# A change to a kernel

A Trainium2 kernel in Tile. Each change is traced through the code before it is run; then its result is given, and at the end why.

## The inputs

From the reference program:

~~~python
kernel_name = 'mk_adj_resnorm_d2_adj_512_56dca3'
def setup_inputs(seed: int = 0):
    np.random.seed(seed)
    _w = jnp.asarray
    def _rec_inputs():
        import jax
        import jax.numpy as jnp
        _gk = jax.random.key(seed)
        x = -0.0003929 + 0.9999 * jax.random.normal(jax.random.fold_in(_gk, 1), (64, 256, 512), jnp.float32)
        _a = jax.random.bernoulli(jax.random.fold_in(_gk, 2), 0.03125, (64, 256, 256))
        _a = jnp.logical_or(_a, jnp.swapaxes(_a, -1, -2))
        _a = jnp.logical_or(_a, jnp.eye(256, dtype=bool))
        _af = _a.astype(jnp.float32)
        _af = _af * jax.random.uniform(jax.random.fold_in(_gk, 3), (64, 256, 256), jnp.float32, 0.05, 1)
        adj = _af
        return x, adj
    x, adj = _rec_inputs()
    def _L0_gnn_setup():
        import jax, jax.numpy as jnp
        import numpy as np
        EPS = 1e-06
        key = jax.random.key(seed)
        k1, k2, k3 = jax.random.split(key, 3)
        B, N, F, O = (8, 4096, 512, 512)
        x = jax.random.normal(k1, (B, N, F), dtype=jnp.float32)
        adj = jax.random.uniform(k2, (B, N, N), dtype=jnp.float32)
        W = jax.random.normal(k3, (O, 2 * F), dtype=jnp.float32) * (1.0 / np.sqrt(2 * F))
        return {'x': x, 'adj': adj, 'W': W}
    _L0_gnn_all = _L0_gnn_setup()
    _L0_gnn_in = {k: v for k, v in _L0_gnn_all.items() if k in ('W', )}
    del _L0_gnn_all
    def _L1_gnn_setup():
        import jax, jax.numpy as jnp
        import numpy as np
        EMBED_DIM = 512
        NUM_HEADS = 8
        HEAD_DIM = EMBED_DIM // NUM_HEADS
        SCALE = HEAD_DIM ** (-0.5)
        B, S = (16, 1024)
        key = jax.random.key(seed)
        ks = jax.random.split(key, 12)
        init = lambda k, shape: jax.random.normal(k, shape, dtype=jnp.float32) * EMBED_DIM ** (-0.5)
        return {'x': jax.random.normal(ks[0], (B, S, EMBED_DIM), dtype=jnp.float32), 'adj_matrix': jax.random.uniform(ks[1], (B, S, S), dtype=jnp.float32), 'bond_matrix': jax.random.uniform(ks[2], (B, S, S), dtype=jnp.float32), 'Wq': init(ks[3], (EMBED_DIM, EMBED_DIM)), 'bq': jnp.zeros((EMBED_DIM,), jnp.float32), 'Wk': init(ks[4], (EMBED_DIM, EMBED_DIM)), 'bk': jnp.zeros((EMBED_DIM,), jnp.float32), 'Wv': init(ks[5], (EMBED_DIM, EMBED_DIM)), 'bv': jnp.zeros((EMBED_DIM,), jnp.float32), 'Wo': init(ks[6], (EMBED_DIM, EMBED_DIM)), 'bo': jnp.zeros((EMBED_DIM,), jnp.float32), 'seq_len': S}
    _L1_gnn_all = _L1_gnn_setup()
    _L1_gnn_in = {k: v for k, v in _L1_gnn_all.items() if k in ('Wq', 'bq', 'Wk', 'bk', 'Wv', 'bv', 'Wo', 'bo', )}
    del _L1_gnn_all
    return {
        "x": x,
        "adj": adj,
        "L0_gnn_W": _L0_gnn_in["W"],
        "L1_gnn_Wq": _L1_gnn_in["Wq"],
        "L1_gnn_bq": _L1_gnn_in["bq"],
        "L1_gnn_Wk": _L1_gnn_in["Wk"],
        "L1_gnn_bk": _L1_gnn_in["bk"],
        "L1_gnn_Wv": _L1_gnn_in["Wv"],
        "L1_gnn_bv": _L1_gnn_in["bv"],
        "L1_gnn_Wo": _L1_gnn_in["Wo"],
        "L1_gnn_bo": _L1_gnn_in["bo"],
    }
~~~

## The kernel

This version passes the check below.

~~~python
from contextlib import ExitStack
import concourse.bass as bass
import concourse.tile as tile
from concourse import mybir
from concourse._compat import with_exitstack
F32 = mybir.dt.float32
AF = mybir.ActivationFunctionType
ALU = mybir.AluOpType
AX = mybir.AxisListType
P = 128
LN_EPS = 1e-5
DEG_EPS = 1e-6
@with_exitstack
def kernel_body(
    ctx: ExitStack,
    tc: tile.TileContext,
    x: bass.AP,
    adj: bass.AP,
    w0t: bass.AP,
    wqt: bass.AP,
    bq: bass.AP,
    wkt: bass.AP,
    bk: bass.AP,
    wvt: bass.AP,
    bv: bass.AP,
    wot: bass.AP,
    bo: bass.AP,
    out: bass.AP,
):
    nc = tc.nc
    B, N, F = x.shape
    H = 8
    D = F // H
    NT = N // P
    FC = F // P
    L = 32
    A = P // L
    QSCALE = 2.0 * D ** -0.5
    const = ctx.enter_context(tc.tile_pool(name="const", bufs=1))
    sb = ctx.enter_context(tc.tile_pool(name="sb", bufs=2))
    small = ctx.enter_context(tc.tile_pool(name="small", bufs=6))
    bounce = ctx.enter_context(tc.tile_pool(name="bounce", bufs=2, space=bass.MemoryType.DRAM))
    ps_sc = ctx.enter_context(tc.tile_pool(name="ps_sc", bufs=4, space=bass.MemoryType.PSUM))
    ps_mm = ctx.enter_context(tc.tile_pool(name="ps_mm", bufs=3, space=bass.MemoryType.PSUM))
    ps_pc = ctx.enter_context(tc.tile_pool(name="ps_pc", bufs=1, space=bass.MemoryType.PSUM))
    def token_rows(tile, dram, a):
        rows = dram.rearrange("(a t l) f -> a l t f", a=A, t=NT)
        return tile[a * L : (a + 1) * L], rows[a]
    xs, adjs, zxs = {}, {}, {}
    def load(b):
        if b >= B:
            return
        zxs[b] = sb.tile([P, A, NT, F // A], F32, tag="z", name=f"z_x_{b}", bufs=4)
        for a in range(A):
            nc.sync.dma_start(
                out=zxs[b][a * L : (a + 1) * L].rearrange("m b t k -> m (b t) k"),
                in_=x[b, :, a * P : (a + 1) * P].rearrange("(g m) k -> m g k", m=L),
            )
        adjs[b] = sb.tile([P, NT, N], F32, tag="adj", name=f"adj_{b}", bufs=5)
        xs[b] = sb.tile([P, NT, F], F32, tag="x", name=f"x_{b}", bufs=5)
        for tile_, dram in ((adjs[b], adj[b]), (xs[b], x[b])):
            for a in range(A):
                dst, src = token_rows(tile_, dram, a)
                nc.sync.dma_start(out=dst, in_=src)
    neg_half = const.tile([P, 1], F32, name="neg_half")
    nc.gpsimd.memset(neg_half, -0.5)
    load(0)
    w0 = const.tile([P, FC, 2, F], F32, name="w0")
    wq = const.tile([P, FC, F], F32, name="wq")
    wk = const.tile([P, FC, F], F32, name="wk")
    wv = const.tile([P, FC, F], F32, name="wv")
    wo = const.tile([P, FC, F], F32, name="wo")
    def load_mixed(dst, dram):
        mixed = dram.rearrange("(a c l) o -> a l c o", a=A, c=FC)
        for a in range(A):
            nc.scalar.dma_start(out=dst[a * L : (a + 1) * L], in_=mixed[a])
    load_mixed(w0[:, :, 1], w0t[F:])
    load_mixed(w0[:, :, 0], w0t[:F])
    for dst, dram in ((wq, wqt), (wk, wkt), (wv, wvt)):
        load_mixed(dst, dram)
    nc.scalar.dma_start(out=wo, in_=wot.rearrange("(c p) o -> p c o", p=P))
    bq_sb = const.tile([P, FC], F32, name="bq_sb")
    bk_sb = const.tile([P, FC], F32, name="bk_sb")
    nc.scalar.dma_start(out=bq_sb, in_=bq)
    nc.scalar.dma_start(out=bk_sb, in_=bk)
    bv_sb = const.tile([P, F], F32, name="bv_sb")
    bo_sb = const.tile([P, F], F32, name="bo_sb")
    nc.scalar.dma_start(out=bv_sb, in_=bv.to_broadcast([P, F]))
    nc.scalar.dma_start(out=bo_sb, in_=bo.to_broadcast([P, F]))
    nc.vector.tensor_scalar(bq_sb, bq_sb, QSCALE, None, ALU.mult)
    def layer_norm(dst, src, tag):
        stats = small.tile([P, 6], F32, tag="stats", name=f"stats_{tag}")
        nc.vector.bn_stats(stats, src)
        mv = small.tile([P, 2], F32, tag="mv", name=f"mv_{tag}")
        nc.vector.bn_aggr(mv, stats)
        ve = small.tile([P, 1], F32, tag="ve", name=f"ve_{tag}")
        nc.gpsimd.tensor_scalar(ve, mv[:, 1:2], LN_EPS, None, ALU.add)
        rstd = small.tile([P, 1], F32, tag="rstd", name=f"rstd_{tag}")
        nc.gpsimd.tensor_tensor(rstd, ve, neg_half, ALU.pow)
        nc.vector.tensor_scalar(dst, src, mv[:, 0:1], rstd, ALU.subtract, ALU.mult)
    def transposed(dst, src, tag):
        C = dst.shape[1]
        way = bounce.tile([NT * A, L, A * C * L], F32, tag=f"way{C}", name=f"way_{tag}")
        nc.sync.dma_start(out=way.rearrange("(t b) m k -> (b m) t k", t=NT), in_=src)
        z = sb.tile([P, NT, A, C * L], F32, tag="z", name=f"z_{tag}", bufs=4)
        for a in range(A):
            nc.sync.dma_start(
                out=z[a * L : (a + 1) * L].rearrange("m t b k -> m (t b) k"),
                in_=way[:, :, a * C * L : (a + 1) * C * L].rearrange("g m k -> m g k"),
            )
        nc.vector.transpose(
            dst.rearrange("p c t (b m) -> p (t b) c m", m=L),
            z.rearrange("p t b (c l) -> p (t b) c l", l=L),
        )
    def transposed_s(dst, src, tag):
        _, _, C, R, _ = dst.shape
        z = sb.tile([P, A, C, R, L], F32, tag="z", name=f"z_{tag}", bufs=4)
        nc.vector.transpose(
            z.rearrange("p a c r l -> p r (a c) l"), src.rearrange("p r (k l) -> p r k l", l=L)
        )
        way = bounce.tile([A, L, A, C * R * L], F32, tag="way_s", name=f"way_{tag}", bufs=4)
        nc.sync.dma_start(
            out=way.rearrange("b l a k -> (b l) (a k)"), in_=z.rearrange("p a c r l -> p (a c r l)")
        )
        for a in range(A):
            nc.sync.dma_start(
                out=dst[a * L : (a + 1) * L].rearrange("l b c r m -> l b (c r m)"),
                in_=way[:, :, a].rearrange("b l k -> l b k"),
            )
    xTs, aTs, ybs, x1Ts, qs, ks, vs, sTs, cTs, pcs = {}, {}, {}, {}, {}, {}, {}, {}, {}, {}
    def prepare(b):
        xTs[b] = sb.tile([P, FC, NT, P], F32, tag="xT", name=f"xT_{b}")
        z = zxs.pop(b)
        for t in range(NT):
            nc.vector.transpose(
                xTs[b][:, :, t].rearrange("p c (b m) -> p b c m", m=L),
                z[:, :, t].rearrange("p b (c l) -> p b c l", l=L),
            )
        deg = small.tile([P, NT], F32, tag="deg", name=f"deg_{b}")
        nc.vector.tensor_reduce(deg, adjs[b], AX.X, ALU.add)
        nc.vector.tensor_scalar(deg, deg, DEG_EPS, None, ALU.max)
        rdeg = small.tile([P, NT], F32, tag="rdeg", name=f"rdeg_{b}")
        nc.vector.reciprocal(rdeg, deg)
        an = sb.tile([P, NT, N], F32, tag="an", name=f"an_{b}")
        for t in range(NT):
            nc.vector.tensor_scalar(an[:, t], adjs[b][:, t], rdeg[:, t : t + 1], None, ALU.mult)
        aTs[b] = sb.tile([P, NT, NT, P], F32, tag="aT", name=f"aT_{b}")
        transposed(aTs[b], an, f"a_{b}")
    def neighbours(b):
        ybs[b] = sb.tile([P, NT, F], F32, tag="yb", name=f"yb_{b}")
        for t in range(NT):
            ps = ps_mm.tile([P, F], F32, tag="mm", name=f"py_{b}_{t}")
            for c in range(FC):
                nc.tensor.matmul(
                    ps, lhsT=xTs[b][:, c, t], rhs=w0[:, c, 1], start=(c == 0), stop=(c == FC - 1)
                )
            nc.scalar.copy(ybs[b][:, t], ps)
    def own(b):
        pos = []
        for t in range(NT):
            ps = ps_mm.tile([P, F], F32, tag="mm", name=f"po_{b}_{t}")
            for c in range(FC):
                nc.tensor.matmul(ps, lhsT=xTs[b][:, c, t], rhs=w0[:, c, 0], start=(c == 0), stop=False)
            pos.append(ps)
        del xTs[b]
        return pos
    def layer0(b, pos):
        aT, yb = aTs.pop(b), ybs.pop(b)
        x1 = xs[b]
        for t in range(NT):
            for j in range(NT):
                nc.tensor.matmul(
                    pos[t], lhsT=aT[:, j, t], rhs=yb[:, j], start=False, stop=(j == NT - 1)
                )
            h = sb.tile([P, F], F32, tag="h", name=f"h0_{b}_{t}", bufs=3)
            nc.vector.scalar_tensor_tensor(h, pos[t], 0.0, x1[:, t], ALU.max, ALU.add)
            layer_norm(x1[:, t], h, f"0_{b}_{t}")
        x1Ts[b] = sb.tile([P, FC, NT, P], F32, tag="x1T", name=f"x1T_{b}", bufs=1)
        transposed(x1Ts[b], x1, f"x1_{b}")
        for t in range(NT):
            nc.gpsimd.tensor_tensor(x1[:, t], x1[:, t], bo_sb, ALU.add)
    def queries_keys(b):
        qs[b] = sb.tile([P, FC, N], F32, tag="qT", name=f"qT_{b}")
        ks[b] = sb.tile([P, FC, N], F32, tag="kT", name=f"kT_{b}")
        x1T = x1Ts[b]
        for fc in range(FC):
            ps = ps_mm.tile([P, 2, N], F32, tag="mm", name=f"pq_{b}_{fc}")
            for j, w in enumerate((wq, wk)):
                for c in range(FC):
                    nc.tensor.matmul(
                        ps[:, j],
                        lhsT=w[:, c, fc * P : (fc + 1) * P],
                        rhs=x1T[:, c],
                        start=(c == 0),
                        stop=(c == FC - 1),
                    )
            for j, (dst, bias, scale) in enumerate(((qs[b], bq_sb, QSCALE), (ks[b], bk_sb, 1.0))):
                nc.scalar.activation(
                    dst[:, fc], ps[:, j], AF.Identity, bias=bias[:, fc : fc + 1], scale=scale
                )
    def values(b):
        vs[b] = sb.tile([P, NT, F], F32, tag="v", name=f"v_{b}")
        x1T = x1Ts.pop(b)
        for t in range(NT):
            ps = ps_mm.tile([P, F], F32, tag="mm", name=f"pv_{b}_{t}")
            for c in range(FC):
                nc.tensor.matmul(
                    ps, lhsT=x1T[:, c, t], rhs=wv[:, c], start=(c == 0), stop=(c == FC - 1)
                )
            nc.vector.tensor_tensor(vs[b][:, t], ps, bv_sb, ALU.add)
    def attend(b, hps):
        qT, kT, aj = qs[b], ks[b], adjs[b]
        scs = {
            (hp, j): ps_sc.tile([P, NT, N], F32, tag="sc", name=f"sc_{b}_{hp}_{j}")
            for hp in hps
            for j in range(2)
        }
        for hp in hps:
            for t in range(NT):
                for j in range(2):
                    d = slice(j * D, (j + 1) * D)
                    nc.tensor.matmul(
                        scs[hp, j][:, t],
                        lhsT=qT[d, hp, t * P : (t + 1) * P],
                        rhs=kT[d, hp].rearrange("d (t b m) -> d b t m", t=NT, m=L),
                        start=True,
                        stop=True,
                    )
        for hp in hps:
            s = sb.tile([P, 2, NT, N], F32, tag="s", name=f"s_{b}_{hp}", bufs=3)
            for j in range(2):
                nc.vector.tensor_tensor(s[:, j], scs[hp, j], aj, ALU.mult)
            nmax = small.tile([P, 2, NT], F32, tag="nmax", name=f"nmax_{b}_{hp}")
            nc.vector.tensor_reduce(nmax, s, AX.X, ALU.max, negate=True)
            total = small.tile([P, 2, NT], F32, tag="total", name=f"total_{b}_{hp}")
            for j in range(2):
                for t in range(NT):
                    nc.scalar.activation(
                        s[:, j, t],
                        s[:, j, t],
                        AF.Exp,
                        bias=nmax[:, j, t : t + 1],
                        accum_out=total[:, j, t : t + 1],
                    )
            rtotal = small.tile([P, 2, NT], F32, tag="rtotal", name=f"rtotal_{b}_{hp}")
            nc.vector.reciprocal(rtotal, total)
            for j in range(2):
                for t in range(NT):
                    nc.vector.tensor_scalar(
                        s[:, j, t], s[:, j, t], rtotal[:, j, t : t + 1], None, ALU.mult
                    )
            sTs[b, hp] = sb.tile([P, A, NT, 2 * NT, L], F32, tag="sT", name=f"sT_{b}_{hp}", bufs=4)
            transposed_s(sTs[b, hp], s.rearrange("p j t k -> p (j t) k"), f"s_{b}_{hp}")
    def context(b, hps):
        if b not in cTs:
            cTs[b] = sb.tile([P, FC, N], F32, tag="ctxT", name=f"ctxT_{b}")
        ps = ps_pc.tile([P, len(hps), N], F32, tag="pc", name=f"pc_{b}_{hps[0]}")
        for n, hp in enumerate(hps):
            sT = sTs.pop((b, hp))
            for c in range(NT):
                for j in range(2):
                    h = 2 * hp + j
                    nc.tensor.matmul(
                        ps[j * D : (j + 1) * D, n],
                        lhsT=vs[b][:, c, h * D : (h + 1) * D],
                        rhs=sT[:, :, c, j * NT : (j + 1) * NT].rearrange("p b t m -> p t b m"),
                        start=(c == 0),
                        stop=(c == NT - 1),
                    )
        nc.scalar.copy(cTs[b][:, hps[0] : hps[-1] + 1], ps)
    def project(b):
        cT, x1 = cTs.pop(b), xs.pop(b)
        o = sb.tile([P, NT, F], F32, tag="o", name=f"o_{b}")
        for t in range(NT):
            ps = ps_mm.tile([P, F], F32, tag="mm", name=f"po1_{b}_{t}")
            for c in range(FC):
                nc.tensor.matmul(
                    ps,
                    lhsT=cT[:, c, t * P : (t + 1) * P],
                    rhs=wo[:, c],
                    start=(c == 0),
                    stop=(c == FC - 1),
                )
            h = sb.tile([P, F], F32, tag="h", name=f"h1_{b}_{t}", bufs=3)
            nc.vector.tensor_tensor(h, ps, x1[:, t], ALU.add)
            layer_norm(o[:, t], h, f"1_{b}_{t}")
        for a in range(A):
            src, dst = token_rows(o, out[b], a)
            nc.sync.dma_start(out=dst, in_=src)
    FIRST, SECOND = (0, 1), (2, 3)
    def iteration(i):
        load(i + 4)
        if 0 <= i < B:
            attend(i, FIRST)
        if 0 <= i + 2 < B:
            neighbours(i + 2)
        if 0 <= i < B:
            attend(i, SECOND)
        if 0 <= i + 2 < B:
            layer0(i + 2, own(i + 2))
        if 0 <= i + 3 < B:
            prepare(i + 3)
        if 0 <= i - 1 < B:
            project(i - 1)
        if 0 <= i < B:
            context(i, FIRST)
        if 0 <= i + 1 < B:
            queries_keys(i + 1)
        if 0 <= i < B:
            context(i, SECOND)
            adjs.pop(i)
        if 0 <= i + 1 < B:
            values(i + 1)
    with tc.manual_schedule(engines={mybir.EngineType.PE}):
        for i in range(-3, B + 1):
            iteration(i)
def kernel(
    x, adj, L0_gnn_W, L1_gnn_Wq, L1_gnn_bq, L1_gnn_Wk, L1_gnn_bk, L1_gnn_Wv, L1_gnn_bv, L1_gnn_Wo, L1_gnn_bo
):
    import numpy as np
    import concourse.bacc as bacc
    from concourse.bass_utils import run_bass_kernel_spmd
    given = {
        "x": x,
        "adj": adj,
        "w0t": np.asarray(L0_gnn_W).T,
        "wqt": np.asarray(L1_gnn_Wq).T,
        "bq": np.asarray(L1_gnn_bq).reshape(-1, P).T,
        "wkt": np.asarray(L1_gnn_Wk).T,
        "bk": np.asarray(L1_gnn_bk).reshape(-1, P).T,
        "wvt": np.asarray(L1_gnn_Wv).T,
        "bv": np.asarray(L1_gnn_bv).reshape(1, -1),
        "wot": np.asarray(L1_gnn_Wo).T,
        "bo": np.asarray(L1_gnn_bo).reshape(1, -1),
    }
    nc = bacc.Bacc("TRN2", target_bir_lowering=False, num_devices=1)
    arrays, args = {}, []
    for name, a in given.items():
        a = np.ascontiguousarray(a)
        arrays[f"in_{name}_dram"] = a
        args.append(
            nc.dram_tensor(f"in_{name}_dram", a.shape, mybir.dt.from_np(a.dtype), kind="ExternalInput").ap()
        )
    out = nc.dram_tensor("out_dram", x.shape, F32, kind="ExternalOutput").ap()
    with tile.TileContext(nc) as tc:
        kernel_body(tc, *args, out)
    r = run_bass_kernel_spmd(nc, [arrays], core_ids=[0])
    return r.results[0]["out_dram"]
~~~

## The check

Each version is built for the chip and then run in the instruction-level simulator with its race detector on. The run must end, and the outputs must be finite and agree with the reference within bounds. A version can fail by a data race, a semaphore race, a deadlock, NaN or inf, wrong values, a read of memory that it has not written, or a refusal by the build. The simulator fills memory that was never written with NaN and refuses most reads of bytes that still belong to an earlier tile. Tile gives a tile its slot at its first write; tiles of one tag take their slots in the order in which the code first writes them, while other ready work may be reordered; a deadlock over slots is found when the kernel is built.

## Change 1, to the kernel above

~~~diff
--- before.py
+++ after.py
@@ -33,61 +33,96 @@
     D = F // H
     NT = N // P
     FC = F // P
+    G = F // 2
     L = 32
     A = P // L
     QSCALE = 2.0 * D ** -0.5
     const = ctx.enter_context(tc.tile_pool(name="const", bufs=1))
-    sb = ctx.enter_context(tc.tile_pool(name="sb", bufs=2))
+    sb = ctx.enter_context(tc.tile_pool(name="sb", bufs=1))
     small = ctx.enter_context(tc.tile_pool(name="small", bufs=6))
     bounce = ctx.enter_context(tc.tile_pool(name="bounce", bufs=2, space=bass.MemoryType.DRAM))
-    ps_sc = ctx.enter_context(tc.tile_pool(name="ps_sc", bufs=4, space=bass.MemoryType.PSUM))
-    ps_mm = ctx.enter_context(tc.tile_pool(name="ps_mm", bufs=3, space=bass.MemoryType.PSUM))
-    ps_pc = ctx.enter_context(tc.tile_pool(name="ps_pc", bufs=1, space=bass.MemoryType.PSUM))
+    banks = ctx.enter_context(tc.tile_pool(name="banks", bufs=8, space=bass.MemoryType.PSUM))
+    def bank(name):
+        return banks.tile([P, F], F32, tag="ps", name=name)
     def token_rows(tile, dram, a):
         rows = dram.rearrange("(a t l) f -> a l t f", a=A, t=NT)
         return tile[a * L : (a + 1) * L], rows[a]
     xs, adjs, zxs = {}, {}, {}
-    def load(b):
+    def load_turned(b):
         if b >= B:
             return
-        zxs[b] = sb.tile([P, A, NT, F // A], F32, tag="z", name=f"z_x_{b}", bufs=4)
+        zxs[b] = sb.tile([P, A, NT, F // A], F32, tag="z", name=f"z_x_{b}", bufs=3)
         for a in range(A):
             nc.sync.dma_start(
                 out=zxs[b][a * L : (a + 1) * L].rearrange("m b t k -> m (b t) k"),
                 in_=x[b, :, a * P : (a + 1) * P].rearrange("(g m) k -> m g k", m=L),
             )
-        adjs[b] = sb.tile([P, NT, N], F32, tag="adj", name=f"adj_{b}", bufs=5)
-        xs[b] = sb.tile([P, NT, F], F32, tag="x", name=f"x_{b}", bufs=5)
-        for tile_, dram in ((adjs[b], adj[b]), (xs[b], x[b])):
-            for a in range(A):
-                dst, src = token_rows(tile_, dram, a)
-                nc.sync.dma_start(out=dst, in_=src)
+    def load_rows(tiles, dram, b, tag):
+        if b >= B:
+            return
+        tiles[b] = sb.tile([P, NT, dram.shape[2]], F32, tag=tag, name=f"{tag}_{b}", bufs=4)
+        for a in range(A):
+            dst, src = token_rows(tiles[b], dram[b], a)
+            nc.sync.dma_start(out=dst, in_=src)
     neg_half = const.tile([P, 1], F32, name="neg_half")
     nc.gpsimd.memset(neg_half, -0.5)
-    load(0)
-    w0 = const.tile([P, FC, 2, F], F32, name="w0")
-    wq = const.tile([P, FC, F], F32, name="wq")
-    wk = const.tile([P, FC, F], F32, name="wk")
-    wv = const.tile([P, FC, F], F32, name="wv")
-    wo = const.tile([P, FC, F], F32, name="wo")
-    def load_mixed(dst, dram):
-        mixed = dram.rearrange("(a c l) o -> a l c o", a=A, c=FC)
-        for a in range(A):
-            nc.scalar.dma_start(out=dst[a * L : (a + 1) * L], in_=mixed[a])
-    load_mixed(w0[:, :, 1], w0t[F:])
-    load_mixed(w0[:, :, 0], w0t[:F])
-    for dst, dram in ((wq, wqt), (wk, wkt), (wv, wvt)):
-        load_mixed(dst, dram)
-    nc.scalar.dma_start(out=wo, in_=wot.rearrange("(c p) o -> p c o", p=P))
-    bq_sb = const.tile([P, FC], F32, name="bq_sb")
-    bk_sb = const.tile([P, FC], F32, name="bk_sb")
-    nc.scalar.dma_start(out=bq_sb, in_=bq)
-    nc.scalar.dma_start(out=bk_sb, in_=bk)
-    bv_sb = const.tile([P, F], F32, name="bv_sb")
+    B11, B21, B22, T1, T2, T3, T4 = range(7)
+    w0 = const.tile([P, 7, 2, 2, G], F32, name="w0")
+    wqk = const.tile([P, 7, 2, 2, G], F32, name="wqk")
+    wv = const.tile([P, 7, 2, G], F32, name="wv")
+    wo = const.tile([P, 7, 2, G], F32, name="wo")
+    def load_blocks(queue, dst, dram, swapped=False, natural=False):
+        for blk, kh, nh in ((B11, 0, 0), (T3, 0, 1), (B21, 1, 0), (B22, 1, 1)):
+            nh ^= swapped
+            cols = dram[:, nh * G : (nh + 1) * G]
+            if natural:
+                rows = cols.rearrange("(c p) o -> p c o", p=P)
+                queue.dma_start(out=dst(slice(None), blk), in_=rows[:, 2 * kh : 2 * kh + 2])
+                continue
+            rows = cols.rearrange("(a c l) o -> a l c o", a=A, c=FC)
+            for a in range(A):
+                queue.dma_start(
+                    out=dst(slice(a * L, (a + 1) * L), blk), in_=rows[a, :, 2 * kh : 2 * kh + 2]
+                )
+    def sum_blocks(engine, w):
+        for dst, a, b in ((T1, T3, B11), (T2, B22, T1), (T3, B22, T3), (T4, B21, T2)):
+            engine.tensor_tensor(w[:, dst], w[:, a], w[:, b], ALU.subtract)
+    load_turned(0)
+    load_blocks(nc.scalar, lambda p, k: w0[p, k, :, 1], w0t[F:])
+    load_blocks(nc.scalar, lambda p, k: w0[p, k, :, 0], w0t[:F])
+    load_rows(adjs, adj, 0, "adj")
+    load_rows(xs, x, 0, "x")
+    load_blocks(nc.scalar, lambda p, k: wqk[p, k, :, 0], wqt, swapped=True)
+    load_blocks(nc.scalar, lambda p, k: wqk[p, k, :, 1], wkt, swapped=True)
+    load_blocks(nc.scalar, lambda p, k: wv[p, k], wvt)
+    load_blocks(nc.scalar, lambda p, k: wo[p, k], wot, natural=True)
+    bqk = const.tile([P, 2, FC], F32, name="bqk")
+    nc.scalar.dma_start(out=bqk[:, 0], in_=bq)
+    nc.scalar.dma_start(out=bqk[:, 1], in_=bk)
+    bvT = const.tile([P, FC], F32, name="bvT")
+    nc.scalar.dma_start(out=bvT, in_=bv.rearrange("o (c p) -> p (o c)", p=P))
     bo_sb = const.tile([P, F], F32, name="bo_sb")
-    nc.scalar.dma_start(out=bv_sb, in_=bv.to_broadcast([P, F]))
     nc.scalar.dma_start(out=bo_sb, in_=bo.to_broadcast([P, F]))
-    nc.vector.tensor_scalar(bq_sb, bq_sb, QSCALE, None, ALU.mult)
+    sum_blocks(nc.vector, w0.rearrange("p k c m o -> p k (c m o)"))
+    nc.vector.tensor_scalar(bqk[:, 0], bqk[:, 0], QSCALE, None, ALU.mult)
+    for k in (B11, T3, B21, B22):
+        nc.vector.tensor_scalar(wqk[:, k, :, 0], wqk[:, k, :, 0], QSCALE, None, ALU.mult)
+    sum_blocks(nc.vector, wqk.rearrange("p k c m o -> p k (c m o)"))
+    sum_blocks(nc.gpsimd, wv.rearrange("p k c o -> p k (c o)"))
+    bv_all = sb.tile([P, FC, P], F32, tag="h", name="bv_all", bufs=3)
+    nc.vector.tensor_copy(bv_all, bvT.unsqueeze(2).to_broadcast([P, FC, P]))
+    ps = bank("p_bv")
+    for n, blocks in enumerate(((B11, B21), (T3, B22))):
+        for c in range(FC):
+            nc.tensor.matmul(
+                ps[:, n * G : (n + 1) * G],
+                lhsT=bv_all[:, c],
+                rhs=wo[:, blocks[c // 2], c % 2],
+                start=(c == 0),
+                stop=(c == FC - 1),
+            )
+    nc.vector.tensor_tensor(bo_sb, ps, bo_sb, ALU.add)
+    sum_blocks(nc.gpsimd, wo.rearrange("p k c o -> p k (c o)"))
     def layer_norm(dst, src, tag):
         stats = small.tile([P, 6], F32, tag="stats", name=f"stats_{tag}")
         nc.vector.bn_stats(stats, src)
@@ -102,7 +137,7 @@
         C = dst.shape[1]
         way = bounce.tile([NT * A, L, A * C * L], F32, tag=f"way{C}", name=f"way_{tag}")
         nc.sync.dma_start(out=way.rearrange("(t b) m k -> (b m) t k", t=NT), in_=src)
-        z = sb.tile([P, NT, A, C * L], F32, tag="z", name=f"z_{tag}", bufs=4)
+        z = sb.tile([P, NT, A, C * L], F32, tag="z", name=f"z_{tag}", bufs=3)
         for a in range(A):
             nc.sync.dma_start(
                 out=z[a * L : (a + 1) * L].rearrange("m t b k -> m (t b) k"),
@@ -114,7 +149,7 @@
         )
     def transposed_s(dst, src, tag):
         _, _, C, R, _ = dst.shape
-        z = sb.tile([P, A, C, R, L], F32, tag="z", name=f"z_{tag}", bufs=4)
+        z = sb.tile([P, A, C, R, L], F32, tag="z", name=f"z_{tag}", bufs=3)
         nc.vector.transpose(
             z.rearrange("p a c r l -> p r (a c) l"), src.rearrange("p r (k l) -> p r k l", l=L)
         )
@@ -127,102 +162,167 @@
                 out=dst[a * L : (a + 1) * L].rearrange("l b c r m -> l b (c r m)"),
                 in_=way[:, :, a].rearrange("b l k -> l b k"),
             )
-    xTs, aTs, ybs, x1Ts, qs, ks, vs, sTs, cTs, pcs = {}, {}, {}, {}, {}, {}, {}, {}, {}, {}
+    def token_sums(src, tag):
+        def block(t, kh):
+            return src[:, 2 * kh : 2 * kh + 2, t]
+        sums = sb.tile([P, 4, 2, P], F32, tag="sums", name=f"sums_{tag}", bufs=3)
+        s1, s2, s3, s4 = (sums[:, k] for k in range(4))
+        nc.gpsimd.tensor_tensor(s1, block(1, 0), block(1, 1), ALU.add)
+        nc.gpsimd.tensor_tensor(s2, s1, block(0, 0), ALU.subtract)
+        nc.gpsimd.tensor_tensor(s3, block(0, 0), block(1, 0), ALU.subtract)
+        nc.gpsimd.tensor_tensor(s4, block(0, 1), s2, ALU.subtract)
+        return {1: block(0, 0), 2: block(0, 1), 3: s4, 4: block(1, 1), 5: s1, 6: s2, 7: s3}
+    WEIGHTS = {1: B11, 2: B21, 3: B22, 4: T4, 5: T1, 6: T2, 7: T3}
+    def winograd(multiply, keep, part, psums):
+        pa, pb, pc = psums
+        def join(ps, t, n):
+            nc.vector.tensor_tensor(part(t, n), ps, part(t, n), ALU.add)
+        multiply(5, pc, True)
+        keep(pc, 1, 1)
+        yield
+        multiply(1, pa, True)
+        keep(pa, 0, 0)
+        yield
+        multiply(3, pc, False)
+        yield
+        multiply(6, pa, False)
+        keep(pa, 0, 1)
+        yield
+        join(pc, 0, 1)
+        multiply(2, pb, True)
+        join(pb, 0, 0)
+        yield
+        multiply(7, pa, False)
+        join(pa, 1, 1)
+        yield
+        multiply(4, pa, False)
+        keep(pa, 1, 0)
+        yield
+    def together(*works):
+        works = [w for w in works if w is not None]
+        while works:
+            works = [w for w in works if next(w, works) is not works]
+    xTs, aTs, x1Ts, qks, vs, sTs, cTs = {}, {}, {}, {}, {}, {}, {}
+    xSs, x1Ss, cSs = {}, {}, {}
     def prepare(b):
-        xTs[b] = sb.tile([P, FC, NT, P], F32, tag="xT", name=f"xT_{b}")
+        xT = sb.tile([P, FC, NT, P], F32, tag="xT", name=f"xT_{b}")
         z = zxs.pop(b)
         for t in range(NT):
             nc.vector.transpose(
-                xTs[b][:, :, t].rearrange("p c (b m) -> p b c m", m=L),
+                xT[:, :, t].rearrange("p c (b m) -> p b c m", m=L),
                 z[:, :, t].rearrange("p b (c l) -> p b c l", l=L),
             )
+        xSs[b] = token_sums(xT, f"x_{b}")
         deg = small.tile([P, NT], F32, tag="deg", name=f"deg_{b}")
         nc.vector.tensor_reduce(deg, adjs[b], AX.X, ALU.add)
         nc.vector.tensor_scalar(deg, deg, DEG_EPS, None, ALU.max)
         rdeg = small.tile([P, NT], F32, tag="rdeg", name=f"rdeg_{b}")
         nc.vector.reciprocal(rdeg, deg)
-        an = sb.tile([P, NT, N], F32, tag="an", name=f"an_{b}")
+        an = sb.tile([P, NT, N], F32, tag="h", name=f"an_{b}", bufs=3)
         for t in range(NT):
             nc.vector.tensor_scalar(an[:, t], adjs[b][:, t], rdeg[:, t : t + 1], None, ALU.mult)
         aTs[b] = sb.tile([P, NT, NT, P], F32, tag="aT", name=f"aT_{b}")
         transposed(aTs[b], an, f"a_{b}")
-    def neighbours(b):
-        ybs[b] = sb.tile([P, NT, F], F32, tag="yb", name=f"yb_{b}")
+    oys = {}
+    def project0(b):
+        left = xSs.pop(b)
+        oy = sb.tile([P, 2, NT, F], F32, tag="oy", name=f"oy_{b}")
+        oys[b] = oy
+        pc, pa, pb = (bank(f"p0{s}_{b}").rearrange("p (m o) -> p m o", m=2) for s in "cab")
+        def multiply(k, ps, start):
+            for c in range(2):
+                nc.tensor.matmul(
+                    ps,
+                    lhsT=left[k][:, c],
+                    rhs=w0[:, WEIGHTS[k], c],
+                    start=start and c == 0,
+                    stop=True,
+                    skip_group_check=True,
+                )
+        def part(t, n):
+            return oy[:, :, t, n * G : (n + 1) * G]
+        def keep(ps, t, n):
+            nc.scalar.copy(part(t, n), ps)
+        return winograd(multiply, keep, part, (pa, pb, pc))
+    def layer0(b):
+        aT, oy, x1 = aTs.pop(b), oys.pop(b), xs[b]
         for t in range(NT):
-            ps = ps_mm.tile([P, F], F32, tag="mm", name=f"py_{b}_{t}")
-            for c in range(FC):
-                nc.tensor.matmul(
-                    ps, lhsT=xTs[b][:, c, t], rhs=w0[:, c, 1], start=(c == 0), stop=(c == FC - 1)
-                )
-            nc.scalar.copy(ybs[b][:, t], ps)
-    def own(b):
-        pos = []
-        for t in range(NT):
-            ps = ps_mm.tile([P, F], F32, tag="mm", name=f"po_{b}_{t}")
-            for c in range(FC):
-                nc.tensor.matmul(ps, lhsT=xTs[b][:, c, t], rhs=w0[:, c, 0], start=(c == 0), stop=False)
-            pos.append(ps)
-        del xTs[b]
-        return pos
-    def layer0(b, pos):
-        aT, yb = aTs.pop(b), ybs.pop(b)
-        x1 = xs[b]
-        for t in range(NT):
+            ps = bank(f"pm_{b}_{t}")
             for j in range(NT):
                 nc.tensor.matmul(
-                    pos[t], lhsT=aT[:, j, t], rhs=yb[:, j], start=False, stop=(j == NT - 1)
+                    ps, lhsT=aT[:, j, t], rhs=oy[:, 1, j], start=(j == 0), stop=(j == NT - 1)
                 )
-            h = sb.tile([P, F], F32, tag="h", name=f"h0_{b}_{t}", bufs=3)
-            nc.vector.scalar_tensor_tensor(h, pos[t], 0.0, x1[:, t], ALU.max, ALU.add)
+            h = oy[:, 0, t]
+            nc.vector.tensor_tensor(h, ps, h, ALU.add)
+            nc.vector.scalar_tensor_tensor(h, h, 0.0, x1[:, t], ALU.max, ALU.add)
             layer_norm(x1[:, t], h, f"0_{b}_{t}")
-        x1Ts[b] = sb.tile([P, FC, NT, P], F32, tag="x1T", name=f"x1T_{b}", bufs=1)
-        transposed(x1Ts[b], x1, f"x1_{b}")
+        x1T = sb.tile([P, FC, NT, P], F32, tag="x1T", name=f"x1T_{b}")
+        transposed(x1T, x1, f"x1_{b}")
         for t in range(NT):
             nc.gpsimd.tensor_tensor(x1[:, t], x1[:, t], bo_sb, ALU.add)
+        x1Ss[b] = token_sums(x1T, f"x1_{b}")
     def queries_keys(b):
-        qs[b] = sb.tile([P, FC, N], F32, tag="qT", name=f"qT_{b}")
-        ks[b] = sb.tile([P, FC, N], F32, tag="kT", name=f"kT_{b}")
-        x1T = x1Ts[b]
-        for fc in range(FC):
-            ps = ps_mm.tile([P, 2, N], F32, tag="mm", name=f"pq_{b}_{fc}")
-            for j, w in enumerate((wq, wk)):
-                for c in range(FC):
-                    nc.tensor.matmul(
-                        ps[:, j],
-                        lhsT=w[:, c, fc * P : (fc + 1) * P],
-                        rhs=x1T[:, c],
-                        start=(c == 0),
-                        stop=(c == FC - 1),
+        left = x1Ss[b]
+        qk = sb.tile([P, 2, FC, N], F32, tag="qk", name=f"qk_{b}")
+        qks[b] = qk
+        pc, pa, pb = (bank(f"pq{s}_{b}").rearrange("p (m j q) -> p m j q", m=2, j=2) for s in "cab")
+        def multiply(k, ps, start):
+            for m in range(2):
+                for j in range(2):
+                    for c in range(2):
+                        nc.tensor.matmul(
+                            ps[:, m, j],
+                            lhsT=wqk[:, WEIGHTS[k], c, m, j * P : (j + 1) * P],
+                            rhs=left[k][:, c],
+                            start=start and m == j == c == 0,
+                            stop=True,
+                            skip_group_check=True,
+                        )
+        def part(t, n):
+            return qk[:, :, 2 * (1 - n) : 2 * (1 - n) + 2, t * P : (t + 1) * P]
+        def keep(ps, t, n):
+            for m in range(2):
+                for j in range(2):
+                    c = 2 * (1 - n) + j
+                    nc.scalar.activation(
+                        part(t, n)[:, m, j], ps[:, m, j], AF.Identity, bias=bqk[:, m, c : c + 1]
                     )
-            for j, (dst, bias, scale) in enumerate(((qs[b], bq_sb, QSCALE), (ks[b], bk_sb, 1.0))):
-                nc.scalar.activation(
-                    dst[:, fc], ps[:, j], AF.Identity, bias=bias[:, fc : fc + 1], scale=scale
+        return winograd(multiply, keep, part, (pa, pb, pc))
+    def thirds(what, b):
+        pc, pa, pb = (bank(f"{what}{s}_{b}")[:, :G] for s in "cab")
+        return pa, pb, pc
+    def right_weights(left, w):
+        def multiply(k, ps, start):
+            for c in range(2):
+                nc.tensor.matmul(
+                    ps,
+                    lhsT=left[k][:, c],
+                    rhs=w[:, WEIGHTS[k], c],
+                    start=start and c == 0,
+                    stop=True,
+                    skip_group_check=True,
                 )
+        return multiply
     def values(b):
-        vs[b] = sb.tile([P, NT, F], F32, tag="v", name=f"v_{b}")
-        x1T = x1Ts.pop(b)
-        for t in range(NT):
-            ps = ps_mm.tile([P, F], F32, tag="mm", name=f"pv_{b}_{t}")
-            for c in range(FC):
-                nc.tensor.matmul(
-                    ps, lhsT=x1T[:, c, t], rhs=wv[:, c], start=(c == 0), stop=(c == FC - 1)
-                )
-            nc.vector.tensor_tensor(vs[b][:, t], ps, bv_sb, ALU.add)
+        left = x1Ss.pop(b)
+        v = sb.tile([P, NT, F], F32, tag="v", name=f"v_{b}", bufs=2)
+        vs[b] = v
+        def part(t, n):
+            return v[:, t, n * G : (n + 1) * G]
+        def keep(ps, t, n):
+            nc.scalar.copy(part(t, n), ps)
+        return winograd(right_weights(left, wv), keep, part, thirds("pv", b))
     def attend(b, hps):
-        qT, kT, aj = qs[b], ks[b], adjs[b]
-        scs = {
-            (hp, j): ps_sc.tile([P, NT, N], F32, tag="sc", name=f"sc_{b}_{hp}_{j}")
-            for hp in hps
-            for j in range(2)
-        }
+        qk, aj = qks[b], adjs[b]
+        scs = {(hp, j): bank(f"sc_{b}_{hp}_{j}").rearrange("p (t k) -> p t k", t=NT) for hp in hps for j in range(2)}
         for hp in hps:
             for t in range(NT):
                 for j in range(2):
                     d = slice(j * D, (j + 1) * D)
                     nc.tensor.matmul(
                         scs[hp, j][:, t],
-                        lhsT=qT[d, hp, t * P : (t + 1) * P],
-                        rhs=kT[d, hp].rearrange("d (t b m) -> d b t m", t=NT, m=L),
+                        lhsT=qk[d, 0, hp, t * P : (t + 1) * P],
+                        rhs=qk[d, 1, hp].rearrange("d (t b m) -> d b t m", t=NT, m=L),
                         start=True,
                         stop=True,
                     )
@@ -253,8 +353,8 @@
             transposed_s(sTs[b, hp], s.rearrange("p j t k -> p (j t) k"), f"s_{b}_{hp}")
     def context(b, hps):
         if b not in cTs:
-            cTs[b] = sb.tile([P, FC, N], F32, tag="ctxT", name=f"ctxT_{b}")
-        ps = ps_pc.tile([P, len(hps), N], F32, tag="pc", name=f"pc_{b}_{hps[0]}")
+            cTs[b] = sb.tile([P, FC, NT, P], F32, tag="ctxT", name=f"ctxT_{b}")
+        ps = bank(f"pc_{b}_{hps[0]}").rearrange("p (n q) -> p n q", n=len(hps))
         for n, hp in enumerate(hps):
             sT = sTs.pop((b, hp))
             for c in range(NT):
@@ -267,50 +367,57 @@
                         start=(c == 0),
                         stop=(c == NT - 1),
                     )
-        nc.scalar.copy(cTs[b][:, hps[0] : hps[-1] + 1], ps)
-    def project(b):
-        cT, x1 = cTs.pop(b), xs.pop(b)
-        o = sb.tile([P, NT, F], F32, tag="o", name=f"o_{b}")
-        for t in range(NT):
-            ps = ps_mm.tile([P, F], F32, tag="mm", name=f"po1_{b}_{t}")
-            for c in range(FC):
-                nc.tensor.matmul(
-                    ps,
-                    lhsT=cT[:, c, t * P : (t + 1) * P],
-                    rhs=wo[:, c],
-                    start=(c == 0),
-                    stop=(c == FC - 1),
-                )
-            h = sb.tile([P, F], F32, tag="h", name=f"h1_{b}_{t}", bufs=3)
-            nc.vector.tensor_tensor(h, ps, x1[:, t], ALU.add)
-            layer_norm(o[:, t], h, f"1_{b}_{t}")
-        for a in range(A):
-            src, dst = token_rows(o, out[b], a)
-            nc.sync.dma_start(out=dst, in_=src)
+        nc.scalar.copy(
+            cTs[b][:, hps[0] : hps[-1] + 1].rearrange("p n t q -> p n (t q)"), ps
+        )
+        if hps[-1] == FC - 1:
+            cSs[b] = token_sums(cTs[b], f"c_{b}")
+    hs = {}
+    def project1(b):
+        cTs.pop(b)
+        left, x1 = cSs.pop(b), xs[b]
+        hs[b] = [sb.tile([P, F], F32, tag="h", name=f"h1_{b}_{t}", bufs=3) for t in range(NT)]
+        def rest(t, n):
+            return x1[:, t, n * G : (n + 1) * G]
+        def part(t, n):
+            return hs[b][t][:, n * G : (n + 1) * G]
+        def keep(ps, t, n):
+            nc.vector.tensor_tensor(part(t, n), ps, rest(t, n), ALU.add)
+        return winograd(right_weights(left, wo), keep, part, thirds("po", b))
+    def finish(b):
+        xs.pop(b)
+        for t, h in enumerate(hs.pop(b)):
+            layer_norm(h, h, f"1_{b}_{t}")
+            for a in range(A):
+                rows = out[b].rearrange("(a t l) f -> a t l f", a=A, t=NT)
+                nc.sync.dma_start(out=rows[a, t], in_=h[a * L : (a + 1) * L])
     FIRST, SECOND = (0, 1), (2, 3)
     def iteration(i):
-        load(i + 4)
+        if i + 4 > 0:
+            load_turned(i + 4)
         if 0 <= i < B:
             attend(i, FIRST)
-        if 0 <= i + 2 < B:
-            neighbours(i + 2)
+        two, end = 0 <= i + 2 < B, 0 <= i - 1 < B
+        together(project0(i + 2) if two else None, project1(i - 1) if end else None)
+        if end:
+            finish(i - 1)
+        if i + 3 > 0:
+            load_rows(xs, x, i + 3, "x")
         if 0 <= i < B:
             attend(i, SECOND)
-        if 0 <= i + 2 < B:
-            layer0(i + 2, own(i + 2))
+            adjs.pop(i)
+        if two:
+            layer0(i + 2)
+        if i + 4 > 0:
+            load_rows(adjs, adj, i + 4, "adj")
         if 0 <= i + 3 < B:
             prepare(i + 3)
-        if 0 <= i - 1 < B:
-            project(i - 1)
         if 0 <= i < B:
             context(i, FIRST)
         if 0 <= i + 1 < B:
-            queries_keys(i + 1)
+            together(queries_keys(i + 1), values(i + 1))
         if 0 <= i < B:
             context(i, SECOND)
-            adjs.pop(i)
-        if 0 <= i + 1 < B:
-            values(i + 1)
     with tc.manual_schedule(engines={mybir.EngineType.PE}):
         for i in range(-3, B + 1):
             iteration(i)
~~~

### Trace

1. Inventory, in diff order.
 - Pools: `sb` defaults to one slot. The three PSUM pools become `banks`, 8 slots, one tag `ps`.
 - Loads: `load` splits into `load_turned` (tag `z`, now 3 slots) and `load_rows` (`adj`, `x`, 4 slots each).
 - Weights: seven blocks each, with `sum_blocks`. `QSCALE` is folded into wq, and `bv` is folded into `bo_sb` through a matmul.
 - `transposed`, `transposed_s`: `z` at 3 slots.
 - New: `token_sums` (tag `sums`, 3 slots), the `winograd` generator, `together`.
 - `prepare`: `an` moves to tag `h`. `project0` with `oy` replaces `neighbours` and `own`.
 - `layer0`, `queries_keys`, `values`, `attend`, `context`, `project1`, `finish`, `iteration` are rewritten around these.

2. Space, in bytes per partition.
 - Const: w0 and wqk 28672 each, wv and wo 14336 each, bo_sb 2048, and neg_half, bqk, bvT 32 each after padding. Sum 88160.
 - `sb`: z 12288, adj 8192, x 16384, h 6144, sums 12288, xT 4096, aT 2048, oy 8192, x1T 4096, qk 8192, v 8192, s 12288, sT 16384, ctxT 4096. Sum 122880.
 - `small`: 9 tags × 6 × 32 = 1728.
 - Total 212768 against about 208 KiB, so very little remains. The Trainium skill on SBUF gives about 208 KiB usable, so this fits narrowly. Any hidden reservation is not printed.
 - PSUM: 8 × 2048 = 16 KiB exactly.

3. Is the algebra right? The T3 slot first holds B12. `sum_blocks` gives T1 = B12−B11, T2 = B22−T1, then T3 = B22−B12 in place, after T1 has read the old value, and T4 = B21−T2. `token_sums` gives S1 = A21+A22, S2 = S1−A11, S3 = A11−A21, S4 = A12−S2.
 - C11: `keep(pa, 0, 0)` stores P1 and the join adds P2.
 - C12: pa = P1+P6 is kept; pc = P5+P3 is joined.
 - C22: P5 is kept; pa = P1+P6+P7 is joined.
 - C21: pa then adds A22·(B21−T2).
 Expanding C21: P1+P6+P7 is the usual U3, and the sign of T4 is reversed, so adding is correct. All four blocks match.

4. Do the operand halves agree? For mixed weights, partition a·32+l of chunk c is feature 128a+32c+l. `2 * kh : 2 * kh + 2` cuts chunks in the weights, and `src[:, 2 * kh : 2 * kh + 2, t]` cuts the same chunks in xT and x1T. wo is natural, and ctxT is natural by `hp`. The cut is consistent for both.

5. Swapped halves for q and k: `nh ^= swapped` puts columns 256–511 in B11. `part` writes chunks `2 * (1 - n)`, so n=0 lands in chunks 2 and 3, and the bias uses the same `c`. Bias enters each of the four output blocks exactly once, at `keep`; joins add none. QSCALE multiplies both wq blocks and bq before the sums.

6. PSUM bits. In `queries_keys`, `start and m == j == c == 0` is true for one matmul per opening product. The Trainium skill on PSUM says that clears the bits of the whole bank in the written quadrants. The other three column groups, at c=0, overwrite clear bits, and c=1 adds. Product 3 on pc and products 6, 7, 4 on pa pass `False` and accumulate. pb opens with `True`. No engine write seeds a bank. Every column read by `keep` has been written: 512 columns in project0 and q/k, and `[:, :G]` in the others.

7. Reading a bank between accumulations: `keep(pc, 1, 1)` reads before product 3 writes it. Tile orders the accesses of two engines to one bank, and the skill allows a synchronised mid-group read. VectorE and ScalarE readers of a shared bank are serialised likewise. `join` has one PSUM input and one SBUF input; its widest pattern has free dimensions 2, 2, 128. GpSimd work in `token_sums` touches SBUF only.

8. The `bv` fold. Rows of `s` are divided by `total`, so they sum to 1 and adding bv to v equals adding bv·Wo to the output. `bv_all[:, c]` repeats bv[128c+p] over 128 columns. rhs uses B11, B21 and then T3, B22, before `sum_blocks(nc.gpsimd, wo...)` overwrites T3; that write must follow the reads. The n=1 start clears bits, not the finished n=0 data. `bvT` loads single-element runs of DRAM: slow, 512 short runs, with a contiguous destination. A builder check on such loads is not visible.

9. Could slots of `z` deadlock? In iteration i, z_x_{i+3} and z_x_{i+4} are held, leaving one slot for the four z_s in turn. Then z_x1_{i+2} takes it and waits for x1T's only slot, held until `values(i+1)`. `prepare(i+3)` frees z_x_{i+3} because xT was read by `project0(i+2)` earlier, so z_a_{i+3} can enter. PE proceeds through context FIRST, q/k and values of i+1, whose sT and sums already exist; x1T is then freed. No cycle.

10. `sums`, first writes per iteration: x1_{i+2}, x_{i+3}, c_i. When x1_{i+2} is written, x_{i+2} and c_{i-1} have been read by project0 and project1. c_i needs x1_{i+1} freed, and `together(queries_keys(i + 1), values(i + 1))` precedes context SECOND. This also closes.

11. Banks: attend FIRST takes 4; the interleaved projections hold pc and pa twice, making 8. p0b waits only for an sc bank, freed by VectorE's product with adj. That needs an `s` slot, emptied through the third `z` slot, and sT slots already freed by the previous iteration's contexts. q/k plus values use at most 6. No release depends on PE work behind the waiter.

12. Other single slots. oy_{i+2} follows layer0(i+1); aT_{i+3} follows layer0(i+2); qk_{i+1} follows attend SECOND of i; ctxT_i follows project1(i−1). `x`: after project1(i−1), images i to i+3 are live, four. `adj`: after attend SECOND, i+1 to i+4, four. `h`: two h1 plus one an, three.

13. Ends. Iteration −3 loads turned 1 and adj 1 and prepares 0 from the initial loads. Iteration −2 projects 0, loads x 1 and runs layer0(0). Iteration −1 makes q/k and v of 0. At i=63 the loads return. At i=64 project1(63) and finish run. `together` compares with the old list as sentinel, so an exhausted generator is dropped.

14. `layer0` adds the aggregate to `oy[:, 0, t]`, applies max 0 and adds x, as before. Neighbour rows `oy[:, 1, j]` are never overwritten by h. `finish` maps rows by (a, t, l), equal to `token_rows`, and normalises h in place with identical addresses.

15. Weighing: no certain fault is found. The remaining risks are the narrow margin, the strided bv load, and extra fp32 rounding from the sums. The riskiest new access is the mid-accumulation bank sharing in `winograd`, closed by the `start` expression and `skip_group_check=True` in each `multiply` together with the tracked reads between products. The forecast is a pass.

Verdict before the run: it passes the check (chance of passing: 80 in 100).

### Result

The version passed the check.

## Why change 1 passed

A near version deadlocked:

~~~text
DeadlockException: Deadlock detected!
Tile x_4_1107 (needed by I-1108, InstDMACopy from kernel.py::66) is waiting for a slot of tag 'x' of pool 'sb' (bufs=4); all of that tag's slots are held by x_0_117, x_1_284, x_2_396, x_3_680.
Tile xT_4_1223 (needed by I-1224, InstStreamTranspose from kernel.py::209) is waiting for a slot of tag 'xT' of pool 'sb' (bufs=1); all of that tag's slots are held by xT_3_796.
Tile v_1_836 (needed by I-911, InstTensorTensor from kernel.py::332) is waiting for a slot of tag 'v' of pool 'sb' (bufs=1); all of that tag's slots are held by v_0_479.
[cut]
~~~

From that version to this one (the hunks that bear on the fault; 6 others are left out):

~~~diff
--- before.py
+++ after.py
@@ -166,5 +166,5 @@
         def block(t, kh):
             return src[:, 2 * kh : 2 * kh + 2, t]
-        sums = sb.tile([P, 4, 2, P], F32, tag="sums", name=f"sums_{tag}", bufs=2)
+        sums = sb.tile([P, 4, 2, P], F32, tag="sums", name=f"sums_{tag}", bufs=3)
         s1, s2, s3, s4 = (sums[:, k] for k in range(4))
         nc.gpsimd.tensor_tensor(s1, block(1, 0), block(1, 1), ALU.add)
@@ -174,26 +174,28 @@
         return {1: block(0, 0), 2: block(0, 1), 3: s4, 4: block(1, 1), 5: s1, 6: s2, 7: s3}
     WEIGHTS = {1: B11, 2: B21, 3: B22, 4: T4, 5: T1, 6: T2, 7: T3}
-    def winograd(multiply, keep, join, last, psums):
+    def winograd(multiply, keep, part, psums):
         pa, pb, pc = psums
+        def join(ps, t, n):
+            nc.vector.tensor_tensor(part(t, n), ps, part(t, n), ALU.add)
         multiply(5, pc, True)
-        m5 = keep(5, pc, 1, 1)
+        keep(pc, 1, 1)
         yield
         multiply(1, pa, True)
-        m1 = keep(1, pa, 0, 0)
+        keep(pa, 0, 0)
         yield
         multiply(3, pc, False)
         yield
         multiply(6, pa, False)
-        u2 = keep(2, pa, 0, 1)
-        yield
-        join(0, 1, pc, u2)
+        keep(pa, 0, 1)
+        yield
+        join(pc, 0, 1)
         multiply(2, pb, True)
-        join(0, 0, pb, m1)
+        join(pb, 0, 0)
         yield
         multiply(7, pa, False)
-        join(1, 1, pa, m5)
+        join(pa, 1, 1)
         yield
         multiply(4, pa, False)
-        last(pa)
+        keep(pa, 1, 0)
         yield
     def together(*works):
@@ -321,17 +306,11 @@
     def values(b):
         left = x1Ss.pop(b)
-        v = sb.tile([P, NT, F], F32, tag="v", name=f"v_{b}")
+        v = sb.tile([P, NT, F], F32, tag="v", name=f"v_{b}", bufs=2)
         vs[b] = v
-        def keep(k, ps, t, n):
-            m = kept(k, b, "v", [P, G])
-            nc.scalar.copy(m, ps)
-            return m
         def part(t, n):
             return v[:, t, n * G : (n + 1) * G]
-        def join(t, n, ps, m):
-            nc.vector.tensor_tensor(part(t, n), ps, m, ALU.add)
-        def last(ps):
-            nc.scalar.copy(part(1, 0), ps)
-        return winograd(right_weights(left, wv), keep, join, last, thirds("pv", b))
+        def keep(ps, t, n):
+            nc.scalar.copy(part(t, n), ps)
+        return winograd(right_weights(left, wv), keep, part, thirds("pv", b))
     def attend(b, hps):
         qk, aj = qks[b], adjs[b]
~~~

The place most likely to break is `v`. In each iteration `together(queries_keys(i + 1), values(i + 1))` precedes `context(i, SECOND)`, so v_{i+1} is first written while v_i is still to be read. PE keeps code order under `manual_schedule`. `values` now takes `bufs=2`. Image 2's v comes only after `context(0, SECOND)` has ended v_0, so two slots suffice.

The near version gave `v` the pool default of one slot. Its message shows the cycle's entry: v_1_836, needed by an InstTensorTensor, waits on v_0_479. That instruction is the first `join` into v. PE can go no further than `multiply(4, pa, False)`, which must follow the `join(1, 1, pa, m5)` that reads the bank, and that join also waits for v_1. `context(0, SECOND)`, which would free v_0, stands later on PE. The x_4 and xT_4 entries follow: `project1(0)` and `project0(3)` come after on PE.

`sums` at two would, by the code, close another cycle: x1_{i+2}, x_{i+3} and c_i are live together, and c_i is needed by work interleaved with the one that frees x_{i+3}. The printed part of the message does not show it, and that variant alone is not run. Slot order comes from the stated rules and the code, not a skill page.

The trace in hindsight. The forecast was right. Two steps carry harmless slips. Step 5 says QSCALE multiplies both wq blocks, but the loop over `(B11, T3, B21, B22)` scales four. Step 11 says p0b waits only for an sc bank, but `join(pc, 0, 1)`, the last access to p0c, comes before `multiply(2, pb, True)`, so p0c's bank can serve as well. Step 10 carries the `sums` count: three live tiles for three slots, rightly ordered. Steps 9, 11 and 12 close z, banks and the other tags, but the two slots of `v` are counted only as 8192 bytes in step 2; its overlap across `context(i, SECOND)`, which the near version broke, was never tested. The byte total recounts to 88160 + 122880 + 1728 = 212768, leaving very little of the about 208 KiB. The pass settles that the build accepts this margin, which step 2 left open, and the short-run `bv` load, on which step 8 had no printed builder check. Neither is timed or run on a chip.

To carry over. When phases are reordered under a fixed PE order, count for each tag the tiles alive between the next image's first write and the previous image's last read, including tags whose depth seems generous.
